# A change to a kernel

A Trainium2 kernel in raw Bass. Each change is traced through the code before it is run; then its result is given, and at the end why.

## The inputs

From the reference program:

~~~python
kernel_name = 'mk_adj_resnorm_d4_adj_r2_501ec7'
~~~

The reference program's inputs, by name, type and shape:

~~~text
x: float32 [128, 64, 384]
adj: float32 [128, 64, 64]
L0_gnn_Wl: float32 [2, 384, 384]
L0_gnn_bl: float32 [2, 384]
L0_gnn_Ws: float32 [2, 384, 384]
L0_gnn_bs: float32 [2, 384]
L0_gnn_Wr: float32 [2, 384, 384]
L0_gnn_br: float32 [2, 384]
L0_gnn_ln_w: float32 [2, 384]
L0_gnn_ln_b: float32 [2, 384]
L1_gnn_Wq: float32 [384, 384]
L1_gnn_Wk: float32 [384, 384]
L1_gnn_Wv: float32 [384, 384]
L1_gnn_bv: float32 [384]
L1_gnn_Wo: float32 [384, 384]
L1_gnn_bo: float32 [384]
L2_gnn_Wq: float32 [384, 384]
L2_gnn_bq: float32 [384]
L2_gnn_Wk: float32 [384, 384]
L2_gnn_bk: float32 [384]
L2_gnn_Wv: float32 [384, 384]
L2_gnn_bv: float32 [384]
L2_gnn_beta: float32 []
L3_gnn_W_left: float32 [2, 384, 384]
L3_gnn_W_right: float32 [2, 384, 384]
L3_gnn_W_lin: float32 [2, 384, 384]
L3_gnn_b_lin: float32 [2, 384]
L3_gnn_ln_a: float32 [2, 384]
L3_gnn_ln_b: float32 [2, 384]
~~~

## The kernel

This version passes the check below. Parts that the changes do not touch are left out, as marked.

~~~python
import concourse.bass as bass
from concourse import mybir
from contextlib import ExitStack
import numpy as np
def four_graph_layers(nc, x, adj, adj_t, weights, vectors, beta, out):
    fp32 = mybir.dt.float32
    fp32r = mybir.dt.float32r
    ALU = mybir.AluOpType
    ACT = mybir.ActivationFunctionType
    AX = mybir.AxisListType
    GRAPHS, N, D = x.shape
    P = 2 * N
    PAIRS = GRAPHS // 2
    C = D // P
    HEADS, HD = 12, 32
    HPC = P // HD
# ... lines 17 to 20 left out
    SCALE = {2: float(D) ** -0.5, 3: float(HD) ** -0.5}
    DIGCN, ATTN, REL = (0, 1), (2, 3), (4, 5)
    ALL = DIGCN + ATTN + REL
    MATS = [(0, 3), (3, 3), (6, 4), (10, 3), (13, 3), (16, 3)]
    VECS = [(0, 5), (5, 5), (10, 2), (12, 3), (15, 3), (18, 3)]
# ... lines 26 to 30 left out
    with ctx:
        def sb(name, shape, dt=fp32):
            return ctx.enter_context(nc.sbuf_tensor(name, shape, dt))
# ... lines 34 to 38 left out
        TARGET = [h0, x1, x2, x3, h3, out_t]
# ... lines 40 to 42 left out
        vec = sb("vec", [P, 2, 5, D])
        beta_col = sb("beta_col", [P, 1])
        beta_scaled = sb("beta_scaled", [P, 1])
        ident = sb("ident", [P, P])
# ... lines 47 to 54 left out
        xt_hi = sb("xt_hi", [P, 2, C, P], fp32r)
# ... lines 56 to 64 left out
        delta = sb("delta", [P, 2, P])
        dsum = sb("dsum", [P, 2, 1])
        denom = sb("denom", [P, 2, 1])
        rinv = sb("rinv", [P, 2, 1])
        delta3 = sb("delta3", [P, 2, 3, P])
        stats = sb("stats", [P, 2, 6])
# ... lines 71 to 77 stand in the diff
        zmv = sb("zmv", [P, 2, 2])
        zln = sb("zln", [P, 2, 3])
        fin = sb("fin", [P, 2, D])
# ... lines 81 to 83 left out
        addend = sb("addend", [P, 2, N])
        add_a = sb("add_a", [P, 2, N])
        add_b = sb("add_b", [P, 2, N])
        scores = sb("scores", [P, HEADS, N])
        shifted = sb("shifted", [P, HEADS, N])
        top = sb("top", [P, 2, HEADS])
        biggest = sb("biggest", [P, 2, HEADS])
        nonzero = sb("nonzero", [P, 2, HEADS])
        probs = sb("probs", [P, HEADS, P])
# ... lines 93 to 104 left out
        masked_u = sb("masked_u", [P, 2, 2, P])
# ... lines 106 to 111 stand in the diff
                self.sem = ctx.enter_context(nc.semaphore(name))
                self.passes = passes
            def upto(self, p, t):
                return self.sem, t + (self.passes.index(p) * PAIRS + 1)
# ... lines 116 to 119 left out
            def upto(self, p, t, b):
                done = self.passes.index(p) * (PAIRS // 2)
                return self.sems[b], (t - b) * (8 * self.n) + 16 * self.n * (done + 1)
# ... lines 123 to 127 left out
        stored = Loads("stored", ALL)
# ... lines 129 to 136 left out
        pool_waits = ctx.enter_context(nc.semaphore("pool_waits"))
        dve_waits = ctx.enter_context(nc.semaphore("dve_waits"))
        sp_waits = ctx.enter_context(nc.semaphore("sp_waits"))
        xt_ready = Count("xt_ready", ALL)
        xt_hi_ready = Count("xt_hi_ready", ALL)
        xt_lo_ready = Count("xt_lo_ready", ALL)
        GRAPH = DIGCN + REL
        u_ready = Count("u_ready", GRAPH)
        logits_ready = Count("logits_ready", GRAPH)
        masked_u_ready = Count("masked_u_ready", REL)
# ... lines 147 to 152 left out
        delta_t_ready = Count("delta_t_ready", GRAPH)
        delta_parts_ready = Count("delta_parts_ready", GRAPH)
        value_ready = [Count(f"value_ready{m}", GRAPH if m == 0 else DIGCN) for m in range(3)]
        value_kept = [Count(f"value_kept{m}", GRAPH if m == 0 else DIGCN) for m in range(3)]
        ctx_ready = Count("ctx_ready", GRAPH)
        ctx_stats = Count("ctx_stats", GRAPH)
        ctx_mean = Count("ctx_mean", GRAPH)
# ... lines 160 to 168 stand in the diff
        m_kept = [Count(f"m_kept{m}", REL) for m in range(2)]
        mt_ready = Count("mt_ready", REL)
        m_hi_ready = Count("m_hi_ready", REL)
        m_lo_ready = Count("m_lo_ready", REL)
# ... lines 173 to 183 left out
        v_kept = Count("v_kept", ATTN)
        addend_parts = Count("addend_parts", (3,))
# ... lines 186 to 198 stand in the diff
        hinv_ready = Count("hinv_ready", ATTN)
# ... lines 200 to 206 left out
        NORMED = (1, 2, 3, 5)
        z_ready = Count("z_ready", NORMED)
# ... lines 209 to 213 left out
        fin_ready = Count("fin_ready", ALL)
        def past(t, n):
            return not isinstance(t, int) or t >= n
# ... lines 217 to 232 left out
        def _(sp):
# ... lines 234 to 246 left out
            for p in ALL:
                if p:
                    end_pass(sp, p - 1, 0)
                def body(s, b, live, p=p):
# ... lines 251 to 276 left out
                    if live(2) and p in NORMED:
                        t = s - 2
                        if past(t, 2):
                            if p == 2:
                                sp.wait_ge(*res_biased.upto(p, t - 2)).then_inc(sp_waits, 1)
# ... lines 282 to 287 stand in the diff
        def _(pe):
            def three(outp, l_hi, l_lo, r_hi, r_lo):
# ... lines 290 to 303 left out
            def token_major(outp, p, m, b, src_hi=xt_hi, src_lo=xt_lo):
                w = p % 2
                return three(outp, lambda c: src_hi[:, b, c], lambda c: src_lo[:, b, c],
                             lambda c: w_hi[:, w, m, c], lambda c: w_lo[:, w, m, c])
# ... lines 308 to 331 left out
            def value(p, t, b, m):
                if past(t, 1):
                    pe.wait_ge(*value_kept[m].upto(p, t - 1))
                token_major(bank[:, m, 0:D], p, m, b).then_inc(value_ready[m].sem, 1)
            def transpose_delta(p, t, b):
# ... lines 337 to 351 stand in the diff
                                            start=(m == 0), stop=(m == parts - 1))
                last.then_inc(ctx_ready.sem, 1)
            def attention(p):
# ... lines 355 to 365 left out
                def transpose_qk(t):
                    for bk, slot, kept, ready in ((Q_BANK, 0, q_kept, qt_ready), (K_BANK, 1, k_kept, kt_ready)):
                        pe.wait_ge(*kept.upto(p, t))
                        for c in range(C):
                            last = nc.tensor.transpose(bank[:, bk, c * P:(c + 1) * P],
# ... lines 371 to 378 stand in the diff
                        last.then_inc(probs_t_ready[c].sem, 1)
                def mix(t, b):
# ... lines 381 to 393 left out
                def score(t):
                    pe.wait_ge(*q_lo_ready.upto(p, t))
                    pe.wait_ge(*kb_lo_ready.upto(p, t))
                    for c in range(C):
                        if past(t, 1):
                            pe.wait_ge(*probs_t_kept[c].upto(p, t - 1))
# ... lines 400 to 406 stand in the diff
                        pe.wait_ge(*heads_ready.upto(p, t + 1))
                    token_major(bank[:, V_BANK, 0:D], p, 3, b, ht_hi, ht_lo).then_inc(proj_ready.sem, 1)
                def transpose_heads(t):
# ... lines 410 to 415 left out
                    last.then_inc(ht_ready.sem, 1)
                def body(s, b, live):
# ... lines 418 to 431 stand in the diff
                        project(s - 3, o)
# ... lines 433 to 435 left out
            def relational(p):
                def body(s, b, live):
                    o = 1 - b
# ... lines 439 to 453 stand in the diff
                    if live(1):
# ... lines 455 to 461 stand in the diff
                        transpose_delta(p, s - 2, b)
                    if live(1):
# ... lines 464 to 473 stand in the diff
# ... lines 474 to 482 left out
        def _(act):
            def take_hi(p, t, b):
                act.wait_ge(*xt_ready.upto(p, t))
                if past(t, 2):
                    if p in DIGCN:
                        act.wait_ge(*value_ready[2].upto(p, t - 2))
                    elif p in ATTN:
# ... lines 490 to 499 stand in the diff
            def take_weights(p, k):
# ... lines 501 to 509 stand in the diff
                if p in NORMED:
                    act.wait_ge(*zln_shift.upto(p, t))
                    act.wait_ge(*z_mean.upto(p, t))
                    nc.scalar.activation(fin[:, b], z[:, b], ACT.Identity, bias=zln[:, b, 2:3],
                                         scale=zln[:, b, 1:2]).then_inc(fin_ready.sem, 1)
                else:
                    act.wait_ge(*offset.upto(p, t))
                    nc.scalar.activation(fin[:, b], y_b[:, b], ACT.Relu).then_inc(fin_ready.sem, 1)
            def exponentials(p, t, b):
# ... lines 519 to 521 left out
                if p in DIGCN:
                    if past(t, 2):
                        act.wait_ge(*denom_ready.upto(p, t - 2))
                    nc.scalar.activation(expo[:, b], logits[:, b], ACT.Exp, bias=low[:, b], scale=-1.0,
                                         accum_out=expsum[:, b]).then_inc(exp_ready.sem, 1)
# ... lines 527 to 552 stand in the diff
                def keep_qk(t):
                    for slot, (ready, kept, bk) in enumerate(((q_ready, q_kept, Q_BANK), (k_ready, k_kept, K_BANK))):
                        act.wait_ge(*ready.upto(p, t))
                        if past(t, 1):
# ... lines 557 to 573 stand in the diff
                    act.wait_ge(*kt_ready.upto(p, t))
                    for r in range(HPC):
                        rows = slice(r * HD, (r + 1) * HD)
                        last = nc.scalar.activation(kb_hi[rows, :, r],
                                                    bank[rows, K_BANK, 0:D].rearrange("p (c j) -> p c j", c=C),
                                                    ACT.Copy)
                        if r % 2:
                            last.then_inc(kb_hi_ready[r // 2].sem, 1)
                def keep_probs_t(t, b, c):
                    act.wait_ge(*probs_t_ready[c].upto(p, t))
                    if past(t, 2):
                        act.wait_ge(*mixed_ready.upto(p, t - 2))
                    nc.scalar.activation(
                        probs_t[:, b, c * HPC:(c + 1) * HPC].rearrange("p h i -> p (h i)"),
                        bank[:, c, :], ACT.Copy).then_inc(probs_t_kept[c].sem, 1)
                def take_heads(t, b):
                    act.wait_ge(*ht_ready.upto(p, t))
                    if past(t, 2):
                        act.wait_ge(*proj_ready.upto(p, t - 2))
                    nc.scalar.activation(ht_hi[:, b].rearrange("p c i -> p (c i)"), xt_ps, ACT.Copy
# ... lines 594 to 625 stand in the diff
                            act.wait_ge(*m_ready[m].upto(p, t))
                            if past(t, 1):
# ... lines 628 to 635 stand in the diff
                        take_hi(p, s, b)
                    if live(2):
                        t = s - 2
# ... lines 639 to 645 stand in the diff
                        act.wait_ge(*mt_ready.upto(p, t))
# ... lines 647 to 656 stand in the diff
                take_weights(0, k)
            for p in ALL:
                if p:
                    end_pass(act, p - 1, 0)
                (digcn if p in DIGCN else attention if p in ATTN else relational)(p)
# ... lines 662 to 668 stand in the diff
# ... lines 669 to 676 left out
            def mask_and_sum(p, t, b):
                dve.wait_ge(*exp_ready.upto(p, t))
# ... lines 679 to 685 stand in the diff
                dve.wait_ge(*delta_ready.upto(p, t))
                if p in DIGCN:
# ... lines 688 to 694 left out
                nc.vector.reciprocal(rinv[:, b], denom[:, b]).then_inc(rinv_ready.sem, 1)
            def ctx_moments(p, t, b):
                dve.wait_ge(*ctx_ready.upto(p, t))
# ... lines 698 to 705 stand in the diff
                dve.wait_ge(*z_stats.upto(p, t))
                if past(t, 2):
                    dve.wait_ge(*zln_shift.upto(p, t - 2)).then_inc(dve_waits, 1)
                nc.vector.bn_aggr(zmv[:, b], zstats[:, b]).then_inc(z_mean.sem, 1)
            def residual(p, t, b):
                dve.wait_ge(*offset.upto(p, t))
                dve.wait_ge(*res_loaded.upto(p, t, b))
                if past(t, 2):
                    dve.wait_ge(*fin_ready.upto(p, t - 2))
                nc.vector.scalar_tensor_tensor(out=z[:, b], in0=y_b[:, b], scalar=0.0, in1=res[:, b],
                                               op0=ALU.max, op1=ALU.add).then_inc(z_ready.sem, 1)
                z_moments(p, t, b)
            def keep_value(p, t, b, m, bk, bias):
                dve.wait_ge(*value_ready[m].upto(p, t))
                if past(t, 2):
                    dve.wait_ge(*ctx_ready.upto(p, t - 2))
                nc.vector.tensor_tensor(values[:, b, m * D:(m + 1) * D], bank[:, bk, 0:D],
                                        vec[:, p % 2, bias], ALU.add).then_inc(value_kept[m].sem, 1)
            def digcn(p):
                def body(s, b, live):
                    o = 1 - b
                    if live(1):
                        t = s - 1
                        dve.wait_ge(*u_ready.upto(p, t))
                        if past(t, 2):
                            dve.wait_ge(*exp_ready.upto(p, t - 2)).then_inc(dve_waits, 1)
                        nc.vector.tensor_tensor_reduce(
                            out=logits[:, o], in0=bank[:, Q_BANK, 0:P], in1=other_graph[:, :],
# ... lines 734 to 747 stand in the diff
                        dve.wait_ge(*delta_t_ready.upto(p, t))
                        if past(t, 2):
                            dve.wait_ge(*ctx_ready.upto(p, t - 2))
# ... lines 751 to 755 left out
            def attention(p):
                def keep_qk(t):
                    for slot, (ready, kept, bk) in enumerate(((q_ready, q_kept, Q_BANK), (k_ready, k_kept, K_BANK))):
                        dve.wait_ge(*ready.upto(p, t))
                        if past(t, 1):
                            dve.wait_ge(*kt_ready.upto(p, t - 1))
                        nc.vector.tensor_tensor(plain[:, slot], bank[:, bk, 0:D], vec[:, p % 2, 1 + slot], ALU.add
                                                ).then_inc(kept.sem, 1)
                def keep_v(t, b):
# ... lines 765 to 767 left out
                    nc.vector.tensor_tensor(
                        v_aug[:, b, 0:HEADS * VS].rearrange("p (h d) -> p h d", h=HEADS)[:, :, 0:HD],
                        bank[:, V_BANK, 0:D].rearrange("p (h d) -> p h d", h=HEADS),
# ... lines 771 to 777 stand in the diff
# ... lines 778 to 781 left out
                def take_q(t):
                    dve.wait_ge(*q_hi_ready.upto(p, t))
                    nc.vector.tensor_tensor(q_lo.rearrange("p c i -> p (c i)"), bank[:, Q_BANK, 0:D],
                                            q_hi.rearrange("p c i -> p (c i)").bitcast(fp32), ALU.subtract
                                            ).then_inc(q_lo_ready.sem, 1)
                def keep_probs_t(t, b, c):
                    dve.wait_ge(*probs_t_ready[c].upto(p, t))
                    if past(t, 2):
                        dve.wait_ge(*mixed_ready.upto(p, t - 2))
                    nc.vector.tensor_copy(probs_t[:, b, c * HPC:(c + 1) * HPC].rearrange("p h i -> p (h i)"),
                                          bank[:, c, :]).then_inc(probs_t_kept[c].sem, 1)
                def take_k(t):
                    for r in range(HPC):
                        if r % 2 == 0:
                            dve.wait_ge(*kb_hi_ready[r // 2].upto(p, t))
                        rows = slice(r * HD, (r + 1) * HD)
                        last = nc.vector.tensor_tensor(kb_lo[rows, :, r],
                                                       bank[rows, K_BANK, 0:D].rearrange("p (c j) -> p c j", c=C),
                                                       kb_hi[rows, :, r].bitcast(fp32), ALU.subtract)
                    last.then_inc(kb_lo_ready.sem, 1)
                def divide(t, b):
# ... lines 803 to 815 left out
                    elif past(t, 1):
                        dve.wait_ge(*z_ready.upto(p, t - 1))
                    nc.vector.tensor_tensor(heads[:, :].rearrange("p (h d) -> p h d", h=HEADS),
                                            mixed[:, :, 0:HD],
# ... lines 820 to 837 stand in the diff
                        largest(s - 2, b)
                    if live(1):
# ... lines 840 to 849 stand in the diff
# ... lines 850 to 872 left out
            def relational(p):
                def body(s, b, live):
                    o = 1 - b
                    if live(2):
# ... lines 877 to 884 left out
                        dve.wait_ge(*masked_u_ready.upto(p, t))
                        if past(t, 2):
                            dve.wait_ge(*exp_ready.upto(p, t - 2))
# ... lines 888 to 908 stand in the diff
# ... lines 909 to 916 left out
        def _(pool):
# ... lines 918 to 960 left out
            def ctx_scale(p, t, b):
# ... lines 962 to 969 stand in the diff
                    pool.wait_ge(*ln_step[0].upto(p, t)).then_inc(pool_waits, 1)
                    nc.gpsimd.tensor_scalar(at[1], at[0], 1e-12, None, ALU.add).then_inc(ln_step[1].sem, 1)
# ... lines 972 to 975 left out
                else:
# ... lines 977 to 983 left out
                    nc.gpsimd.tensor_scalar(at[3], at[2], 1e-3, None, ALU.add).then_inc(ln_extra[0].sem, 1)
                    pool.wait_ge(*ln_extra[0].upto(p, t))
                    nc.gpsimd.tensor_tensor(at[4], at[3], minus_one[:, :], ALU.pow).then_inc(ln_extra[1].sem, 1)
# ... lines 987 to 1014 stand in the diff
# ... lines 1015 to 1017 left out
                    if live(1):
# ... lines 1019 to 1023 left out
                        nc.gpsimd.tensor_tensor(umask[:, o, 0], edges[:, o], triangle[:, 0], ALU.mult
                                                ).then_inc(umask_low_ready.sem, 1)
# ... lines 1026 to 1035 stand in the diff
                    o = 1 - b
                    if live(1):
# ... lines 1038 to 1044 stand in the diff
                        else:
                            nc.gpsimd.tensor_scalar(add_a[:, o], edges_c[:, o], 0.0, -1.0, ALU.is_gt, ALU.add
# ... lines 1047 to 1056 left out
                    if live(3) and p == 2:
                        t = s - 3
                        pool.wait_ge(*res_loaded.upto(p, t, o))
                        if past(t, 2):
                            pool.wait_ge(*z_ready.upto(p, t - 2))
                        nc.gpsimd.tensor_tensor(y[:, o], res[:, o], vec[:, p % 2, 1], ALU.add
                                                ).then_inc(res_biased.sem, 1)
                    if live(3) and p == 3:
                        z_scale(p, s - 3, o)
                    if live(2) and p == 3:
                        t = s - 2
                        pool.wait_ge(*heads_ready.upto(p, t))
                        pool.wait_ge(*res_loaded.upto(p, t, b))
                        if past(t, 2):
                            pool.wait_ge(*fin_ready.upto(p, t - 2))
                        nc.gpsimd.tensor_tensor(z[:, b], heads[:, :], res[:, b], ALU.add
# ... lines 1073 to 1084 stand in the diff
            for p in ALL:
# ... lines 1086 to 1089 left out
def kernel(**inputs):
# ... lines 1091 to 1093 left out
    D, P = 384, 128
# ... lines 1095 to 1127 left out
~~~

## The check

Each version is built for the chip and then run in the instruction-level simulator with its race detector on. The run must end, and the outputs must be finite and agree with the reference within bounds. A version can fail by a data race, a semaphore race, a deadlock, NaN or inf, wrong values, a read of memory that it has not written, or a refusal by the build. The simulator fills memory that was never written with NaN and refuses most reads of bytes that still belong to an earlier tile.

## Change 1, to the kernel above

~~~diff
--- before.py
+++ after.py
@@ -71,7 +71,6 @@
         mv = sb("mv", [P, 2, 2])
         ln = sb("ln", [P, 2, 8])
         y = sb("y", [P, 2, D])
-        y_g = sb("y_g", [P, 2, D])
         y_b = sb("y_b", [P, 2, D])
         z = sb("z", [P, 2, D])
         zstats = sb("zstats", [P, 2, 6])
@@ -106,6 +105,7 @@
         delta_t = sb("delta_t", [P, 2, P])
         bank = ctx.enter_context(nc.psum_tensor("bank", [P, 8, 512], fp32))
         MIX_BANK, Q_BANK, V_BANK, K_BANK, T_BANK = 3, 4, 5, 6, 7
+        MT_BANK = 2
         xt_ps = bank[:, T_BANK, 0:D]
         class Count:
             def __init__(self, name, passes):
@@ -160,9 +160,7 @@
         ln_step = [Count(f"ln_step{k}", GRAPH) for k in range(3)]
         ln_extra = [Count(f"ln_extra{k}", REL) for k in range(2)]
         ln_scale = Count("ln_scale", GRAPH)
-        ln_shift = Count("ln_shift", GRAPH)
-        normed = Count("normed", GRAPH)
-        gained = Count("gained", GRAPH)
+        centred = Count("centred", GRAPH)
         offset = Count("offset", GRAPH)
         xt_plain_ready = Count("xt_plain_ready", DIGCN)
         m_ready = [Count(f"m_ready{m}", REL) for m in range(2)]
@@ -186,13 +184,13 @@
         addend_mask = Count("addend_mask", (3,))
         addend_mask2 = Count("addend_mask2", (3,))
         addend_ready = Count("addend_ready", ATTN)
-        scores_ready = Count("scores_ready", ATTN)
-        scores_kept = Count("scores_kept", ATTN)
-        top_ready = Count("top_ready", ATTN)
+        scores_ready = [Count(f"scores_ready{c}", ATTN) for c in range(C)]
+        scores_kept = [Count(f"scores_kept{c}", ATTN) for c in range(C)]
+        top_ready = [Count(f"top_ready{c}", ATTN) for c in range(C)]
         biggest_ready = Count("biggest_ready", (2,))
         nonzero_ready = Count("nonzero_ready", (2,))
-        shifted_ready = Count("shifted_ready", ATTN)
-        probs_ready = Count("probs_ready", ATTN)
+        shifted_ready = [Count(f"shifted_ready{c}", ATTN) for c in range(C)]
+        probs_ready = [Count(f"probs_ready{c}", ATTN) for c in range(C)]
         probs_t_ready = [Count(f"probs_t_ready{c}", ATTN) for c in range(C)]
         probs_t_kept = [Count(f"probs_t_kept{c}", ATTN) for c in range(C)]
         mixed_ready = Count("mixed_ready", ATTN)
@@ -282,6 +280,9 @@
                             else:
                                 sp.wait_ge(*z_ready.upto(p, t - 2)).then_inc(sp_waits, 1)
                         sp.dma_start(res[:, b], RESIDUAL[p][t]).then_inc(res_loaded.sems[b], 16)
+                    if live(4):
+                        sp.wait_ge(*fin_ready.upto(p, s - 4)).then_inc(sp_waits, 1)
+                        sp.dma_start(TARGET[p][s - 4], fin[:, b]).then_inc(stored.sems[b], 16)
                 over_pairs(sp, body)
             end_pass(sp, ALL[-1], 0)
         @block.tensor
@@ -337,15 +338,18 @@
                 pe.wait_ge(*delta_ready.upto(p, t))
                 if past(t, 1):
                     pe.wait_ge(*delta_parts_ready.upto(p, t - 1))
-                nc.tensor.transpose(bank[:, K_BANK, 0:P], delta[:, b], ident[:, :]
-                                    ).then_inc(delta_t_ready.sem, 1)
+                if p in DIGCN:
+                    outp = bank[:, K_BANK, 0:P]
+                else:
+                    outp = bank[:, Q_BANK, 2 * P:3 * P]
+                nc.tensor.transpose(outp, delta[:, b], ident[:, :]).then_inc(delta_t_ready.sem, 1)
             def context(p, t, b):
                 pe.wait_ge(*delta_parts_ready.upto(p, t))
                 parts = 3 if p in DIGCN else 1
                 for m in range(parts):
                     pe.wait_ge(*value_kept[m].upto(p, t))
                 if past(t, 1):
-                    pe.wait_ge(*normed.upto(p, t - 1))
+                    pe.wait_ge(*centred.upto(p, t - 1))
                 for m in range(parts):
                     left = delta3[:, b, m] if p in DIGCN else delta_t[:, b]
                     last = nc.tensor.matmul(bank[:, V_BANK, 0:D], left, values[:, b, m * D:(m + 1) * D],
@@ -371,8 +375,8 @@
                                                        plain[:, slot, c * P:(c + 1) * P], ident[:, :])
                         last.then_inc(ready.sem, 1)
                 def transpose_probs(t):
-                    pe.wait_ge(*probs_ready.upto(p, t))
                     for c in range(C):
+                        pe.wait_ge(*probs_ready[c].upto(p, t))
                         for r in range(HPC):
                             last = nc.tensor.transpose(bank[:, c, r * P:(r + 1) * P], probs[:, c * HPC + r],
                                                        ident[:, :])
@@ -400,7 +404,7 @@
                         for k, (l, r) in enumerate(((q_hi, kb_hi), (q_hi, kb_lo), (q_lo, kb_hi))):
                             last = nc.tensor.matmul(bank[:, c, :], l[:, c], r[:, c].rearrange("p r j -> p (r j)"),
                                                     start=(k == 0), stop=(k == 2))
-                    last.then_inc(scores_ready.sem, 1)
+                        last.then_inc(scores_ready[c].sem, 1)
                 def project(t, b):
                     pe.wait_ge(*ht_lo_ready.upto(p, t))
                     if before_last(t):
@@ -418,14 +422,16 @@
                     o = 1 - b
                     if live(1):
                         qkv(s - 1, o)
+                    if live(2):
+                        transpose_probs(s - 2)
+                    if live(1):
                         transpose_qk(s - 1)
-                    if live(2):
-                        transpose_probs(s - 2)
-                        mix(s - 2, b)
                     if live(0):
                         if p == 2 and past(s, 3):
                             pe.wait_ge(*ht_lo_ready.upto(p, s - 3))
                         transpose_x(p, s, b)
+                    if live(2):
+                        mix(s - 2, b)
                     if live(1):
                         score(s - 1)
                     if live(3) and p == 2:
@@ -439,15 +445,15 @@
                     if live(1):
                         t = s - 1
                         pe.wait_ge(*xt_lo_ready.upto(p, t))
-                        if past(t, 1):
-                            pe.wait_ge(*m_lo_ready.upto(p, t - 1))
                         for m in range(2):
+                            if past(t, 1):
+                                pe.wait_ge(*m_kept[m].upto(p, t - 1))
                             token_major(bank[:, m, 0:D], p, m, o).then_inc(m_ready[m].sem, 1)
                     if live(2):
                         t = s - 2
                         pe.wait_ge(*m_lo_ready.upto(p, t))
                         if past(t, 1):
-                            pe.wait_ge(*masked_u_ready.upto(p, t - 1))
+                            pe.wait_ge(*delta_parts_ready.upto(p, t - 1))
                         three(bank[:, Q_BANK, 0:2 * P],
                               lambda c: xt_hi[:, b, c], lambda c: xt_lo[:, b, c],
                               lambda c: m_hi[:, b, c], lambda c: m_lo[:, b, c]).then_inc(u_ready.sem, 1)
@@ -455,7 +461,7 @@
                         t = s - 1
                         if past(t, 1):
                             pe.wait_ge(*value_kept[0].upto(p, t - 1))
-                        token_major(bank[:, 2, 0:D], p, 2, o).then_inc(value_ready[0].sem, 1)
+                        token_major(bank[:, K_BANK, 0:D], p, 2, o).then_inc(value_ready[0].sem, 1)
                     if live(0):
                         transpose_x(p, s, b)
                     if live(2):
@@ -464,10 +470,12 @@
                         t = s - 1
                         for m in range(2):
                             pe.wait_ge(*m_kept[m].upto(p, t))
+                        if past(t, 1):
+                            pe.wait_ge(*m_lo_ready.upto(p, t - 1))
                         for c in range(C):
                             for m in range(2):
                                 at = (2 * c + m) * P
-                                last = nc.tensor.transpose(bank[:, at // 512, at % 512:at % 512 + P],
+                                last = nc.tensor.transpose(bank[:, MT_BANK + at // 512, at % 512:at % 512 + P],
                                                            plain[:, m, c * P:(c + 1) * P], ident[:, :])
                         last.then_inc(mt_ready.sem, 1)
                     if live(2):
@@ -490,10 +498,10 @@
                         act.wait_ge(*v_ready.upto(p, t - 2))
                     else:
                         act.wait_ge(*u_ready.upto(p, t - 2))
+                nc.scalar.activation(xt_hi[:, b].rearrange("p c i -> p (c i)"), xt_ps, ACT.Copy
+                                     ).then_inc(xt_hi_ready.sem, 1)
                 if p in DIGCN:
                     nc.scalar.activation(plain[:, b], xt_ps, ACT.Copy).then_inc(xt_plain_ready.sem, 1)
-                nc.scalar.activation(xt_hi[:, b].rearrange("p c i -> p (c i)"), xt_ps, ACT.Copy
-                                     ).then_inc(xt_hi_ready.sem, 1)
             def split_head(p, s):
                 if isinstance(s, int) and p + 1 < len(ALL) and 1 <= s <= MATS[p + 1][1]:
                     take_weights(p + 1, s - 1)
@@ -501,9 +509,6 @@
                 m = MATS[p][0] + k
                 act.wait_ge(weights_in[m % 2], 16 * (m // 2 + 1))
                 nc.scalar.activation(w_hi[:, p % 2, k], w_raw[:, m % 2], ACT.Copy).then_inc(weights_hi, 1)
-            def store(p, t, b):
-                act.wait_ge(*fin_ready.upto(p, t))
-                act.dma_start(TARGET[p][t], fin[:, b]).then_inc(stored.sems[b], 16)
             def finish(p, t, b):
                 if past(t, 2):
                     act.wait_ge(*stored.upto(p, t - 2, b))
@@ -527,26 +532,15 @@
                 else:
                     nc.scalar.activation(expo[:, b], logits[:, b], ACT.Exp, scale=1.0 / TEMPER
                                          ).then_inc(exp_ready.sem, 1)
-            def normalise(p, t, b):
-                act.wait_ge(*ln_shift.upto(p, t))
-                act.wait_ge(*ctx_ready.upto(p, t))
-                if past(t, 2):
-                    act.wait_ge(*gained.upto(p, t - 2))
-                nc.scalar.activation(y[:, b], bank[:, V_BANK, 0:D], ACT.Identity, bias=ln[:, b, 7:8],
-                                     scale=ln[:, b, 6:7]).then_inc(normed.sem, 1)
             def digcn(p):
                 def body(s, b, live):
                     o = 1 - b
+                    if live(1):
+                        exponentials(p, s - 1, o)
                     if live(4):
-                        store(p, s - 4, b)
-                    if live(1):
-                        exponentials(p, s - 1, o)
+                        finish(p, s - 4, b)
                     if live(0):
                         take_hi(p, s, b)
-                    if live(3):
-                        finish(p, s - 3, o)
-                    if live(2):
-                        normalise(p, s - 2, b)
                     split_head(p, s)
                 over_pairs(act, body)
             def attention(p):
@@ -557,17 +551,20 @@
                             act.wait_ge(*kt_ready.upto(p, t - 1))
                         nc.scalar.activation(plain[:, slot], bank[:, bk, 0:D], ACT.Copy).then_inc(kept.sem, 1)
                 def exponentials_of_heads(t):
-                    act.wait_ge(*shifted_ready.upto(p, t))
-                    if past(t, 1):
-                        act.wait_ge(*probs_t_ready[C - 1].upto(p, t - 1))
-                    for g in range(2):
-                        half = slice(g * N, g * N + N)
-                        last = nc.scalar.activation(probs[half, :, half], shifted[half], ACT.Exp, scale=SCALE[p])
-                    last.then_inc(probs_ready.sem, 1)
+                    for c in range(C):
+                        act.wait_ge(*shifted_ready[c].upto(p, t))
+                        if past(t, 1):
+                            act.wait_ge(*probs_t_ready[c].upto(p, t - 1))
+                        for g in range(2):
+                            half = slice(g * N, g * N + N)
+                            last = nc.scalar.activation(probs[half, c * HPC:(c + 1) * HPC, half],
+                                                        shifted[half, c * HPC:(c + 1) * HPC], ACT.Exp,
+                                                        scale=SCALE[p])
+                        last.then_inc(probs_ready[c].sem, 1)
                 def take_q(t):
                     act.wait_ge(*qt_ready.upto(p, t))
                     if past(t, 1):
-                        act.wait_ge(*scores_ready.upto(p, t - 1))
+                        act.wait_ge(*scores_ready[C - 1].upto(p, t - 1))
                     nc.scalar.activation(q_hi.rearrange("p c i -> p (c i)"), bank[:, Q_BANK, 0:D], ACT.Copy
                                          ).then_inc(q_hi_ready.sem, 1)
                 def take_k(t):
@@ -594,32 +591,27 @@
                                          ).then_inc(ht_hi_ready.sem, 1)
                 def body(s, b, live):
                     o = 1 - b
-                    if live(2):
-                        exponentials_of_heads(s - 2)
+                    if live(1) and p == 2:
+                        keep_qk(s - 1)
+                    if live(2):
+                        keep_probs_t(s - 2, b, 0)
+                        keep_probs_t(s - 2, b, 2)
+                    if live(1):
+                        take_q(s - 1)
+                        take_k(s - 1)
+                    if live(0):
+                        take_hi(p, s, b)
+                    if live(1):
+                        exponentials_of_heads(s - 1)
+                    if live(2) and p == 2:
+                        take_heads(s - 2, b)
                     if live(4):
                         finish(p, s - 4, b)
-                        store(p, s - 4, b)
-                    if live(1):
-                        if p == 2:
-                            keep_qk(s - 1)
-                        take_q(s - 1)
-                    if live(2):
-                        keep_probs_t(s - 2, b, 0)
-                    if live(1):
-                        take_k(s - 1)
-                    if live(2):
-                        keep_probs_t(s - 2, b, 2)
-                    if live(0):
-                        take_hi(p, s, b)
-                    if live(2) and p == 2:
-                        take_heads(s - 2, b)
                     split_head(p, s)
                 over_pairs(act, body)
             def relational(p):
                 def body(s, b, live):
                     o = 1 - b
-                    if live(4):
-                        store(p, s - 4, b)
                     if live(1):
                         t = s - 1
                         for m in range(2):
@@ -628,8 +620,6 @@
                                 act.wait_ge(*mt_ready.upto(p, t - 1))
                             nc.scalar.activation(plain[:, m], bank[:, m, 0:D], ACT.Copy
                                                  ).then_inc(m_kept[m].sem, 1)
-                    if live(3):
-                        normalise(p, s - 3, o)
                     if live(2):
                         exponentials(p, s - 2, b)
                     if live(0):
@@ -639,7 +629,7 @@
                         act.wait_ge(*delta_t_ready.upto(p, t))
                         if past(t, 2):
                             act.wait_ge(*ctx_ready.upto(p, t - 2))
-                        nc.scalar.activation(delta_t[:, b], bank[:, K_BANK, 0:P], ACT.Copy
+                        nc.scalar.activation(delta_t[:, b], bank[:, Q_BANK, 2 * P:3 * P], ACT.Copy
                                              ).then_inc(delta_parts_ready.sem, 1)
                     if live(1):
                         t = s - 1
@@ -647,10 +637,10 @@
                         if past(t, 2):
                             act.wait_ge(*u_ready.upto(p, t - 2))
                         nc.scalar.activation(m_hi[:, o].rearrange("p c i -> p (c i)"),
-                                             bank[:, 0:2, :].rearrange("p k i -> p (k i)")[:, 0:2 * D],
+                                             bank[:, MT_BANK:MT_BANK + 2, :].rearrange("p k i -> p (k i)")[:, 0:2 * D],
                                              ACT.Copy).then_inc(m_hi_ready.sem, 1)
-                    if live(3):
-                        finish(p, s - 3, o)
+                    if live(4):
+                        finish(p, s - 4, b)
                     split_head(p, s)
                 over_pairs(act, body)
             for k in range(MATS[0][1]):
@@ -662,7 +652,7 @@
         @block.vector
         def _(dve):
             def take_lo(p, t, b):
-                dve.wait_ge(*xt_hi_ready.upto(p, t))
+                dve.wait_ge(*(xt_plain_ready if p in DIGCN else xt_hi_ready).upto(p, t))
                 nc.vector.tensor_tensor(xt_lo[:, b].rearrange("p c i -> p (c i)"), xt_ps,
                                         xt_hi[:, b].rearrange("p c i -> p (c i)").bitcast(fp32),
                                         ALU.subtract).then_inc(xt_lo_ready.sem, 1)
@@ -679,7 +669,7 @@
                 dve.wait_ge(*edges_loaded.upto(p, t, b))
                 if past(t, 2):
                     dve.wait_ge(*delta_t_ready.upto(p, t - 2))
-                    dve.wait_ge(*ln_shift.upto(p, t - 2)).then_inc(dve_waits, 1)
+                    dve.wait_ge(*ln_scale.upto(p, t - 2)).then_inc(dve_waits, 1)
                 nc.vector.tensor_tensor_reduce(out=delta[:, b], in0=expo[:, b], in1=edges[:, b], scale=1.0,
                                                scalar=0.0, op0=ALU.mult, op1=ALU.add,
                                                accum_out=dsum[:, b]).then_inc(delta_ready.sem, 1)
@@ -698,8 +688,21 @@
                 nc.vector.bn_stats(stats[:, b], bank[:, V_BANK, 0:D]).then_inc(ctx_stats.sem, 1)
                 dve.wait_ge(*ctx_stats.upto(p, t))
                 if past(t, 2):
-                    dve.wait_ge(*ln_shift.upto(p, t - 2)).then_inc(dve_waits, 1)
+                    dve.wait_ge(*ln_scale.upto(p, t - 2)).then_inc(dve_waits, 1)
                 nc.vector.bn_aggr(mv[:, b], stats[:, b]).then_inc(ctx_mean.sem, 1)
+            def centre(p, t, b):
+                dve.wait_ge(*ctx_mean.upto(p, t))
+                nc.vector.scalar_tensor_tensor(out=y[:, b], in0=bank[:, V_BANK, 0:D], scalar=mv[:, b, 0:1],
+                                               in1=vec[:, p % 2, VECS[p][1] - 2], op0=ALU.subtract,
+                                               op1=ALU.mult).then_inc(centred.sem, 1)
+            def scale_and_offset(p, t, b):
+                dve.wait_ge(*centred.upto(p, t))
+                if p not in NORMED and past(t, 2):
+                    dve.wait_ge(*fin_ready.upto(p, t - 2))
+                dve.wait_ge(*ln_scale.upto(p, t)).then_inc(dve_waits, 1)
+                nc.vector.scalar_tensor_tensor(out=y_b[:, b], in0=y[:, b], scalar=ln[:, b, 6:7],
+                                               in1=vec[:, p % 2, VECS[p][1] - 1], op0=ALU.mult,
+                                               op1=ALU.add).then_inc(offset.sem, 1)
             def z_moments(p, t, b):
                 dve.wait_ge(*z_ready.upto(p, t))
                 nc.vector.bn_stats(zstats[:, b], z[:, b]).then_inc(z_stats.sem, 1)
@@ -734,14 +737,19 @@
                             scale=-1.0 / TEMPER, scalar=3.0e38, op0=ALU.add, op1=ALU.min,
                             accum_out=low[:, o]).then_inc(logits_ready.sem, 1)
                         mask_and_sum(p, t, o)
-                        keep_value(p, t, o, 0, 0, 0)
-                        keep_value(p, t, o, 1, 1, 1)
+                    if live(3):
+                        scale_and_offset(p, s - 3, o)
+                    if live(1):
+                        keep_value(p, s - 1, o, 0, 0, 0)
                     if live(3) and p in NORMED:
                         residual(p, s - 3, o)
+                    if live(1):
+                        keep_value(p, s - 1, o, 1, 1, 1)
                     if live(0):
                         take_lo(p, s, b)
                     if live(2):
                         ctx_moments(p, s - 2, b)
+                        centre(p, s - 2, b)
                     if live(1):
                         t = s - 1
                         keep_value(p, t, o, 2, 2, 2)
@@ -771,7 +779,7 @@
                         vec[:, p % 2, 0].rearrange("p (h d) -> p h d", h=HEADS), ALU.add
                     ).then_inc(v_kept.sem, 1)
                 def largest(t, b):
-                    dve.wait_ge(*scores_kept.upto(p, t))
+                    dve.wait_ge(*scores_kept[C - 1].upto(p, t))
                     nc.vector.tensor_reduce(biggest[:, b], scores[:, :, :], AX.X, ALU.max,
                                             apply_absolute_value=True).then_inc(biggest_ready.sem, 1)
                     dve.wait_ge(*biggest_ready.upto(p, t))
@@ -820,18 +828,22 @@
                                             factor[:, b].unsqueeze(2).broadcast_to([P, HEADS, HD]),
                                             ALU.mult).then_inc(heads_ready.sem, 1)
                 def keep_scores(t, b):
-                    dve.wait_ge(*scores_ready.upto(p, t))
                     dve.wait_ge(*addend_ready.upto(p, t))
-                    if past(t, 1):
-                        dve.wait_ge(*shifted_ready.upto(p, t - 1))
-                    for g in range(2):
-                        half = slice(g * N, g * N + N)
-                        last = nc.vector.tensor_tensor(
-                            scores[half], bank[half, 0:C, :].rearrange("p c (r j) -> p (c r) j", j=P)[:, :, half],
-                            addend[half, b].unsqueeze(1).broadcast_to([N, HEADS, N]), ALU.add)
-                    last.then_inc(scores_kept.sem, 1)
-                    dve.wait_ge(*scores_kept.upto(p, t))
-                    nc.vector.tensor_reduce(top[:, b], scores[:, :, :], AX.X, ALU.max).then_inc(top_ready.sem, 1)
+                    for c in range(C):
+                        heads_of_c = slice(c * HPC, (c + 1) * HPC)
+                        dve.wait_ge(*scores_ready[c].upto(p, t))
+                        if past(t, 1):
+                            dve.wait_ge(*shifted_ready[c].upto(p, t - 1))
+                        for g in range(2):
+                            half = slice(g * N, g * N + N)
+                            last = nc.vector.tensor_tensor(
+                                scores[half, heads_of_c],
+                                bank[half, c, :].rearrange("p (r j) -> p r j", j=P)[:, :, half],
+                                addend[half, b].unsqueeze(1).broadcast_to([N, HPC, N]), ALU.add)
+                        last.then_inc(scores_kept[c].sem, 1)
+                        dve.wait_ge(*scores_kept[c].upto(p, t))
+                        nc.vector.tensor_reduce(top[:, b, heads_of_c], scores[:, heads_of_c], AX.X, ALU.max
+                                                ).then_inc(top_ready[c].sem, 1)
                 def body(s, b, live):
                     o = 1 - b
                     if live(2) and p == 2:
@@ -840,10 +852,10 @@
                         if p == 3:
                             keep_qk(s - 1)
                         keep_v(s - 1, o)
+                    if live(2):
+                        keep_probs_t(s - 2, b, 1)
+                    if live(1):
                         take_q(s - 1)
-                    if live(2):
-                        keep_probs_t(s - 2, b, 1)
-                    if live(1):
                         take_k(s - 1)
                     if live(3) and p == 3:
                         z_moments(p, s - 3, o)
@@ -888,21 +900,24 @@
                         nc.vector.tensor_tensor(logits[:, b], masked_u[:, b, 0], masked_u[:, b, 1], ALU.add
                                                 ).then_inc(logits_ready.sem, 1)
                         mask_and_sum(p, t, b)
-                    if live(1):
-                        keep_value(p, s - 1, o, 0, 2, 0)
+                    if live(3):
+                        scale_and_offset(p, s - 3, o)
+                    if live(1):
+                        keep_value(p, s - 1, o, 0, K_BANK, 0)
                     if live(0):
                         take_lo(p, s, b)
+                    if live(3) and p in NORMED:
+                        residual(p, s - 3, o)
                     if live(1):
                         t = s - 1
                         dve.wait_ge(*m_hi_ready.upto(p, t))
                         nc.vector.tensor_tensor(m_lo[:, o].rearrange("p c i -> p (c i)"),
-                                                bank[:, 0:2, :].rearrange("p k i -> p (k i)")[:, 0:2 * D],
+                                                bank[:, MT_BANK:MT_BANK + 2, :].rearrange("p k i -> p (k i)")[:, 0:2 * D],
                                                 m_hi[:, o].rearrange("p c i -> p (c i)").bitcast(fp32),
                                                 ALU.subtract).then_inc(m_lo_ready.sem, 1)
-                    if live(3) and p in NORMED:
-                        residual(p, s - 3, o)
                     if live(2):
                         ctx_moments(p, s - 2, b)
+                        centre(p, s - 2, b)
                     split_tail(p, s)
                 over_pairs(dve, body)
             for k in range(MATS[0][1]):
@@ -962,8 +977,8 @@
                 pool.wait_ge(*ctx_mean.upto(p, t))
                 pool.wait_ge(*rinv_ready.upto(p, t))
                 if past(t, 2):
-                    pool.wait_ge(*normed.upto(p, t - 2)).then_inc(pool_waits, 1)
-                mean, var, r = mv[:, b, 0:1], mv[:, b, 1:2], rinv[:, b]
+                    pool.wait_ge(*offset.upto(p, t - 2)).then_inc(pool_waits, 1)
+                var, r = mv[:, b, 1:2], rinv[:, b]
                 at = [ln[:, b, k:k + 1] for k in range(8)]
                 if p in DIGCN:
                     nc.gpsimd.tensor_scalar(at[0], var, r, r, ALU.mult, ALU.mult).then_inc(ln_step[0].sem, 1)
@@ -987,28 +1002,12 @@
                     pool.wait_ge(*ln_extra[1].upto(p, t)).then_inc(pool_waits, 1)
                     inv = at[4]
                 nc.gpsimd.tensor_scalar(at[6], inv, r, None, ALU.mult).then_inc(ln_scale.sem, 1)
-                pool.wait_ge(*ln_scale.upto(p, t)).then_inc(pool_waits, 1)
-                nc.gpsimd.tensor_scalar(at[7], mean, at[6], -1.0, ALU.mult, ALU.mult).then_inc(ln_shift.sem, 1)
-            def gain_and_offset(p, t, b):
-                g_row, b_row = VECS[p][1] - 2, VECS[p][1] - 1
-                pool.wait_ge(*normed.upto(p, t))
-                nc.gpsimd.tensor_tensor(y_g[:, b], y[:, b], vec[:, p % 2, g_row], ALU.mult
-                                        ).then_inc(gained.sem, 1)
-                pool.wait_ge(*gained.upto(p, t))
-                if past(t, 2):
-                    if p in NORMED:
-                        pool.wait_ge(*z_ready.upto(p, t - 2))
-                    else:
-                        pool.wait_ge(*fin_ready.upto(p, t - 2))
-                nc.gpsimd.tensor_tensor(y_b[:, b], y_g[:, b], vec[:, p % 2, b_row], ALU.add
-                                        ).then_inc(offset.sem, 1)
             def digcn(p):
                 def body(s, b, live):
                     if live(3) and p in NORMED:
                         z_scale(p, s - 3, 1 - b)
                     if live(2):
                         ctx_scale(p, s - 2, b)
-                        gain_and_offset(p, s - 2, b)
                 over_pairs(pool, body)
             def relational(p):
                 def body(s, b, live):
@@ -1026,10 +1025,8 @@
                         pool.wait_ge(*umask_low_ready.upto(p, t))
                         nc.gpsimd.tensor_tensor(umask[:, o, 1], edges_t[:, o], triangle[:, 1], ALU.mult
                                                 ).then_inc(umask_ready.sem, 1)
-                    if live(3):
-                        gain_and_offset(p, s - 3, o)
-                        if p in NORMED:
-                            z_scale(p, s - 3, o)
+                    if live(3) and p in NORMED:
+                        z_scale(p, s - 3, o)
                 over_pairs(pool, body)
             def attention(p):
                 def body(s, b, live):
@@ -1038,7 +1035,7 @@
                         t = s - 1
                         pool.wait_ge(*edges_c_loaded.upto(p, t, o))
                         if past(t, 2):
-                            pool.wait_ge(*scores_kept.upto(p, t - 2)).then_inc(pool_waits, 1)
+                            pool.wait_ge(*scores_kept[C - 1].upto(p, t - 2)).then_inc(pool_waits, 1)
                         if p == 2:
                             nc.gpsimd.tensor_scalar(addend[:, o], edges_c[:, o], 2.0 / SCALE[2], None, ALU.mult
                                                     ).then_inc(addend_ready.sem, 1)
@@ -1073,12 +1070,15 @@
                                                 ).then_inc(z_ready.sem, 1)
                     if live(1):
                         t = s - 1
-                        pool.wait_ge(*top_ready.upto(p, t))
-                        if past(t, 1):
-                            pool.wait_ge(*probs_ready.upto(p, t - 1))
-                        nc.gpsimd.tensor_tensor(shifted[:, :, :], scores[:, :, :],
-                                                top[:, o].unsqueeze(2).broadcast_to([P, HEADS, N]),
-                                                ALU.subtract).then_inc(shifted_ready.sem, 1)
+                        for c in range(C):
+                            heads_of_c = slice(c * HPC, (c + 1) * HPC)
+                            pool.wait_ge(*top_ready[c].upto(p, t))
+                            if past(t, 1):
+                                pool.wait_ge(*probs_ready[c].upto(p, t - 1))
+                            nc.gpsimd.tensor_tensor(
+                                shifted[:, heads_of_c], scores[:, heads_of_c],
+                                top[:, o, heads_of_c].unsqueeze(2).broadcast_to([P, HPC, N]),
+                                ALU.subtract).then_inc(shifted_ready[c].sem, 1)
                     if live(3) and p == 2:
                         z_scale(p, s - 3, o)
                 over_pairs(pool, body)
~~~

### Trace

1. Hunks in order.
 - `y_g` dropped. `MT_BANK = 2` added.
 - `ln_shift`, `normed`, `gained` give way to `centred`. Five attention counters become lists of `C` = 384/128 = 3.
 - SP now stores `fin[:, b]` at `live(4)`.
 - PE: relational `transpose_delta` moves to bank 4, columns 256:384. `context` waits on `centred`. `transpose_probs` and `score` count per bank. Attention body order changes. Relational m transposes go to banks 2 and 3, the value to bank 6.
 - ACT: `xt_hi` is written before `plain`; `store` and `normalise` removed; `finish` at s-4; attention exponentials at s-1, per c.
 - DVE: `take_lo` waits on `xt_plain_ready` in DIGCN; `centre` and `scale_and_offset` added; `keep_scores` per c.
 - Pool: `gain_and_offset` and at[7] removed; shift per c.

2. Algebra. Old: ((x·s − mean·s)·g)+b with s = at[6]. New: `in0=bank[:, V_BANK, 0:D], scalar=mv[:, b, 0:1] ... subtract ... mult`, then `scalar=ln[:, b, 6:7]`, mult, add. That is (x−mean)·g·s+b, the same value. The rows `VECS[p][1]-2` and `-1` match the removed `g_row` and `b_row`. Each instruction has one PSUM tensor input and one SBUF input, within the Trainium skill's limit of one PSUM tensor input on VectorE; outputs are fp32 in SBUF.

3. Are the pointer scalars stale? `centre` waits `ctx_mean.upto(p, t)` after `bn_aggr`; `scale_and_offset` waits `centred` and `ln_scale`. The read-after-write hazard that the Trainium skill's VectorE page warns of is closed in both.

4. Slot reuse. y[b]: `centre(t)` runs at s=t+2; the reader `scale_and_offset(t-2)` ran at s=t+1, earlier on the same engine, and `centre(t)`'s own wait on `ctx_mean(t)`, counted after that reader, covers it. mv[b]: `bn_aggr(t)` waits `ln_scale(t-2)` for Pool, and DVE's own `centred(t-2)` wait lies at s=t+1. ln[b]: Pool waits `offset.upto(p, t - 2)`, which follows DVE's read of at[6]. rinv: at[6] is Pool's last reader, so `ln_scale(t-2)` covers it. y_b: in passes 1 and 5 the reader is `residual` on DVE itself, covered by DVE's wait on `centred(t)`, counted after it; in 0 and 4 it is ACT, covered by `fin_ready(t-2)`.

5. V_BANK: `context(t)` waits `centred(t-1)`. That comes after `bn_stats(t-1)` and is the last V_BANK reader, ACT's `normalise` being gone. No second engine reads the bank.

6. DIGCN `take_lo` waits `xt_plain_ready(t)`. Is xt_hi finished? ScalarE is strict FIFO by the Trainium skill's PSUM page, and `plain` is the later of two activations, so its completion follows xt_hi's. It also keeps ACT and DVE from reading bank 7 together, which waiting on `xt_hi_ready` would have allowed.

7. Relational banks.
 - Banks 0,1: m(t) waits `m_kept[m](t-1)`; ACT's copy to `plain` is now their only reader.
 - MT: (2c+m)·128 runs 0 to 640, so bank 2 and columns 0:256 of bank 3; readers slice `[:, 0:2*D]` = 768. PE waits `m_lo_ready(t-1)`, which follows `m_hi_ready(t-1)`.
 - Bank 6: value(t) waits `value_kept[0](t-1)`; `keep_value(..., K_BANK, 0)` reads the same bank.
 - Bank 4: u in 0:256, delta transpose in 256:384. Could PE write while DVE reads u? `transpose_delta(t)` waits `delta_ready(t)`, which passes through exp, logits and `masked_u`. The next u waits `delta_parts_ready(t-1)`, counted by ACT's copy out of 256:384. The u group is closed before the transpose, so cleared bits cost nothing.

8. Relational order at a middle s. PE: m(s-1), u(s-2), value(s-1), x(s), delta(s-2), mt(s-1), context(s-2). ACT: m_kept(s-1), exp(s-2), hi(s), delta copy, m_hi, finish(s-4). DVE: masked_u(s-2), delta, offset(s-3), value, lo, residual, m_lo, moments, centre. `scale_and_offset(s-3)` needs Pool's `ln_scale(s-3)`, which rests on `ctx_mean(s-3)` of DVE's previous trip. Pool's exact place for `ctx_scale` is left out; at s-2 or s-3 as the first work it closes. No cycle in the printed lines. First trips t=0,1 skip the past-waits.

9. DIGCN: Pool does z_scale(s-3), then ctx_scale(s-2). DVE does offset(s-3), residual(s-3), then moments(s-2) in the same order. `mask_and_sum(s-1)` asks `ln_scale(s-3)`, done in Pool's trip s-1. ACT `finish(s-4)` has offset or z from DVE's trip s-1. Clear.

10. SP store. Does SP blocking on `fin_ready(s-4)` starve a load it needs? `finish(s-4)` is in ACT's trip s, behind `take_hi(s)`; the printed residual load for s-2 precedes the store, and printed consumers use t ≤ s. The residual load waits at most on `z_ready(s-4)`, from trip s-1. ACT's `finish(t)` waits `stored(t-2)`, issued by SP two trips earlier. s-4 has parity b, so `fin[:, b]` and `stored.sems[b]` are right. Whether SP's `over_pairs` reaches stage 4 is in left-out lines; ACT used stage 4 through the same helper with the same arguments.

11. Attention data. `score` counts after the third matmul of each c. `keep_scores` reads bank c only, writes scores and top for heads 4c:4c+4, and waits `shifted_ready[c](t-1)`. Pool waits `top_ready[c](t)`, which is after `scores_kept[c]`, and `probs_ready[c](t-1)` before overwriting shifted. ACT waits `shifted_ready[c](t)` and `probs_t_ready[c](t-1)` before overwriting probs. PE's transpose into bank c waits `probs_ready[c]`, which implies DVE has left bank c; score(t) into c waits `probs_t_kept[c](t-1)`. Different c use different banks, so no collision. top's slot o is t's slot on both sides.

12. Attention order at s. PE: qkv(s-1), probs(s-2), qk(s-1), x(s), mix(s-2), score(s-1). ACT: keep_qk, probs_t 0 and 2, take_q, take_k, hi(s), exp(s-1), heads(s-2). probs(s-2) rests on exp(s-2), now in ACT's trip s-1. DVE matches: v(s-1), probs_t 1, q, k. Pool in pass 3 waits `heads_ready(s-2)` before shifting s-1; that needs mix, fed by ACT before exp and by DVE before keep_scores. Question: does x(s) before mix form a cycle through `ht_lo_ready(s-3)`? `take_heads(s-3)` is in ACT's trip s-1; DVE's matching line is left out, so nothing printed closes a cycle.

13. Semaphores grow by ten for lists and fall by two; the full total cannot be formed. The hidden users of renamed counters cannot be checked. SBUF shrinks by 3 KiB per partition.

14. Forecast: no printed line races or cycles. The riskiest new access is the relational delta transpose sharing bank 4 with u, closed by `pe.wait_ge(*delta_parts_ready.upto(p, t - 1))` and `delta_ready`. Remaining doubt is a deadlock from the reordered attention body.

Verdict before the run: it passes the check (chance of passing: 85 in 100).

### Result

The version deadlocked.

~~~text
DeadlockException: Deadlock detected!
simulate(): machine quiescent with 41 timeline(s) still parked — deadlock:
  core 0 I-2990: parked on SemWait { wait: SyncWait { sync_type: semaphore, id: 194, ant_name: Some("probs_ready0"), wait_mode: sem_ge_imm, wait_value: Some(68), wait_reg: None }, receive_overhead_ns: 29 }
  core 0 I-3011: parked on De
~~~

## Trying a fix

The cut message shows a wait for `probs_ready0` to reach 68. If `PAIRS` is 64, which is likely, that is pass 3, t = 3; PE's `transpose_probs(3)` at s = 5 fits. In pass 3 at s = 4, Pool's addition into `z[:, b]` for t = 2 waits `fin_ready.upto(p, t - 2)`, hence `finish(0)`. ACT now runs `finish(p, s - 4, b)` after `exponentials_of_heads(s - 1)`, hence after `shifted_ready[c](3)`. Pool makes that shift only after its blocked addition: a cycle. The change set it off by placing `finish` behind exponentials moved to s-1. A repair must complete `finish(s-4)` before those exponentials. Reordering Pool would also serve; moving `finish` keeps Pool's order. Relational and DIGCN waiters ask only for `fin_ready(s-5)`, one trip earlier.

~~~diff
--- before.py
+++ after.py
@@ -602,10 +602,10 @@
                     if live(0):
                         take_hi(p, s, b)
+                    if live(4):
+                        finish(p, s - 4, b)
                     if live(1):
                         exponentials_of_heads(s - 1)
                     if live(2) and p == 2:
                         take_heads(s - 2, b)
-                    if live(4):
-                        finish(p, s - 4, b)
                     split_head(p, s)
                 over_pairs(act, body)
~~~

In pass 3, `finish(s-4)` needs `zln_shift(s-4)` and `z_mean(s-4)` from trip s-1, and `stored(s-6)` from SP's trip s-2. None needs the exponentials of trip s, so Pool's addition and shift can follow. No count or space changes. Pass 2 takes the same order, and its left-out output lines are a small risk. Passes 4 and 5, with the moved banks, may not have run yet and could show a second fault. Chance of passing: 82 in 100.

The patched version passed the check.

The run confirms that placing `finish` before the exponentials removes the cycle; the patched version was not run on a chip. It cures the fault. By the printed lines `PAIRS` is 128 // 2 = 64, so 68 is t = 3 of pass 3; the cycle itself stands in printed lines. The exponentials now queue behind `finish` in pass 2 too, though Pool's block is `p == 3` only. By the printed lines that block could instead follow the shift loop, so "must complete" is too strong. "ask only" is false: SP's store waits `fin_ready.upto(p, s - 4)` in every pass.

## Why change 1 failed

ACT and Pool run their instructions in program order and stop at an unmet wait; the page that step 6 names calls the ScalarE and GpSimdE queues strict FIFO, so a chip would hang too (not run). Before the change, ACT ran `exponentials_of_heads(s - 2)`, whose shift Pool had made in trip s-1, so `finish(s-4)` did not depend on a shift of its own trip.

The trace in hindsight. Step 12 went wrong. It wrote that Pool in pass 3 "waits `heads_ready(s-2)` before shifting s-1" and followed only that wait. The same block holds three waits, and the third, `pool.wait_ge(*fin_ready.upto(p, t - 2))`, was never traced. The step's list of ACT work, ending "exp(s-1), heads(s-2)", also dropped finish(s-4), which the changed body puts after both. With both written out at s = 4, the cycle stands in printed lines.

Step 10 placed finish(s-4) "behind `take_hi(s)`", which omits that in attention it is also behind `exponentials_of_heads(s - 1)`. In DIGCN the placement is false: the changed body runs `finish(p, s - 4, b)` before `take_hi(p, s, b)`. The step also gave the residual load's wait as `z_ready(s-4)`, but in pass 2 the printed wait is on `res_biased`, and in pass 3 Pool gives `z_ready(s-4)` in trip s-2, not s-1. Step 14 named the reordered attention body as the remaining doubt, but "no printed line races or cycles" was false.

Two smaller slips did not cause the deadlock. Step 2 said that each new instruction has one PSUM tensor input, but `scale_and_offset` reads `y` and `vec`, both in SBUF. Step 8 said that t=0,1 skip the past-waits, but a wait under `past(t, 1)` already runs at t = 1.

The counts in step 13, ten more and two fewer semaphores and 3 KiB saved per partition, are right.

To carry over. When a change moves a waiting instruction on an in-order engine, list every wait that precedes its supply on the engines that feed it. Check, through other engines too, whether any of them asks for work now queued behind the moved instruction. Trace this also at the first trips where the `past` guards hold.
